# A change to a kernel

A Trainium2 kernel in raw Bass. Each change is traced through the code before it is run; then its result is given, and at the end why.

## The inputs

The reference program's inputs, by name, type and shape:

~~~text
L0_attn_x: float32 [4, 512, 256]
L0_attn_Wx: float32 [512, 256]
L0_attn_Wz: float32 [512, 256]
L0_attn_WB: float32 [8192, 256]
L0_attn_WC: float32 [8192, 256]
L0_attn_Wdt: float32 [64, 256]
L0_attn_Wlam: float32 [64, 256]
L0_attn_Wth: float32 [4096, 256]
L0_attn_A_log: float32 [64]
L0_attn_Bn_w: float32 [128]
L0_attn_Cn_w: float32 [128]
L0_attn_B_bias: float32 [64, 128]
L0_attn_C_bias: float32 [64, 128]
L0_attn_Wout: float32 [256, 512]
L0_ffn_Wr: float32 [64, 256]
L0_ffn_Wg: float32 [64, 256, 96]
L0_ffn_Wu: float32 [64, 256, 96]
L0_ffn_Wd: float32 [64, 96, 256]
~~~

## The kernel

This version passes the check below. Parts that the changes do not touch are left out, as marked.

~~~python
from contextlib import ExitStack
import numpy as np
import concourse.bass as bass
from concourse import mybir
F32 = mybir.dt.float32
F32R = mybir.dt.float32r
ALU = mybir.AluOpType
ACT = mybir.ActivationFunctionType
AX_X = mybir.AxisListType.X
P = 128
BATCH, SEQ, D = 4, 512, 256
KD = D // P
NE, NI, TOPK = 64, 96, 8
GE = 4
GT = GE * NI // P
NG = NE // GE
GW = 3 * GT * D
PIECE = GW // GT
NT = NG * GT
TT = SEQ // P
LAG = 2
NH, HP, NS = 64, 8, 128
NP = NH // 2
CL = 64
NC = SEQ // CL
DIN = NH * HP
KI = DIN // P
UN = 4
PW = 2 * HP
ROWW = 2 * SEQ + NC
BCW, THW = 4 * KD * P, KD * P
EPS_LN, EPS_NORM = 1e-5, 1e-6
MAGIC = 12582912.0
TWO_PI = 6.283185
class Event:
    unit = 1
    def __init__(self, all_events, ctx, nc, name, ahead=0):
        self.sem, self.ahead = ctx.enter_context(nc.semaphore(name)), 1 + ahead
        all_events.append(self)
    def give_ahead(self, eng):
        eng.sem_inc(self.sem, self.ahead)
    def wait(self, eng, count):
        if isinstance(count, int) and count + self.ahead <= 1:
            return
        eng.wait_ge(self.sem, count * self.unit + self.ahead)
    def hold(self, eng, count):
        self.wait(eng, count)
        eng.nop(nofuse=True)
    def mark(self, ins):
        ins.then_inc(self.sem, self.unit)
class Arrival(Event):
    unit = 16
def split_matmul(e, dst, pairs, start, stop):
    n, c, ins = len(pairs) * 3, 0, None
    for (ah, al), (mh, ml) in pairs:
        for a, m in ((ah, mh), (al, mh), (ah, ml)):
            ins = e.matmul(dst, a, m, start=start and c == 0, stop=stop and c == n - 1,
                           skip_group_check=not (start and stop))
            c += 1
    return ins
def build(nc, x_in, w_ffn, w_router, w_bc, w_th, w_x, w_z, w_dtl, w_dth, a_log, w_out, bias_in, norm_w_in,
          sel_ffn_in, ident_in, cst_in, out):
    with ExitStack() as ctx:
        events = []
        def ev(name, ahead=0):
            return Event(events, ctx, nc, name, ahead)
        def arr(name):
            return Arrival(events, ctx, nc, name)
        def sb_in(c):
            return lambda name, shape, dt=F32: c.enter_context(nc.sbuf_tensor(name, shape, dt))
        bank = [ctx.enter_context(nc.psum_tensor(f"bank{i}", [P, SEQ], F32)) for i in range(8)]
        sb = sb_in(ctx)
        xT = sb("xT", [P, KD, SEQ])
        xn = sb("xn", [P, KD, SEQ + 2])
        xh, xl = sb("xh", [P, KD, SEQ], F32R), sb("xl", [P, KD, SEQ], F32R)
        xc, sq = sb("xc", [P, KD, SEQ]), sb("sq", [P, KD, SEQ])
        std, rstd = sb("std", [P, TT]), sb("rstd", [P, TT])
        eps_ln, eps_nm, magic, half_pi = (sb(n, [P, 1]) for n in ("eps_ln", "eps_nm", "magic", "half_pi"))
        mean_w = sb("mean_w", [P, P])
        zero_w = sb("zero_w", [P, P], F32R)
        ident = sb("ident", [P, P])
        wr_sb = sb("wr_sb", [P, KD, NE])
        CST = {}
# ... lines 84 to 88 left out
        cst = sb("cst", [P, at_col])
        constant = lambda n: cst[:, CST[n][0]:CST[n][0] + CST[n][1]]
        row_sel = sb("row_sel", [P, P], F32R)
        one_hot = sb("one_hot", [P, P + 6], F32R)
# ... lines 93 to 95 left out
            sel_raw = sb("sel_raw", [2 * GE, GT, P])
            lmax, wsum, wrec = sb("lmax", [P, TT]), sb("wsum", [P, TT]), sb("wrec", [P, TT])
            lg, ex, rest, wsel, comb = (sb(n, [P, TT, NE]) for n in ("lg", "ex", "rest", "wsel", "comb"))
            top = sb("top", [P, TT, TOPK])
            comb_h, comb_l = sb("comb_h", [NE, SEQ], F32R), sb("comb_l", [NE, SEQ], F32R)
            comb_rows = [sb(f"comb_rows{i}", [2 * GE, SEQ], F32R) for i in range(2)]
            w_raw = [sb(f"w_raw{i}", [P, GW]) for i in range(2)]
            w_hi = [sb(f"w_hi{i}", [P, GW], F32R) for i in range(2)]
            w_lo = [sb(f"w_lo{i}", [P, GW], F32R) for i in range(2)]
            sg, h1, hf = ([sb(f"{n}{i}", [P, SEQ]) for i in range(2)] for n in ("sg", "h1_", "hf"))
            h_hi = [sb(f"h_hi{i}", [P, SEQ], F32R) for i in range(3)]
            h_lo = [sb(f"h_lo{i}", [P, SEQ], F32R) for i in range(3)]
        comb_dram = nc.dram_tensor("comb_dram", [NE, 2, SEQ], F32R, kind="Internal").ap().bitcast(F32)
        attn_ctx = ctx
        sb = sb_in(attn_ctx)
        xbc = [sb(f"xbc{i}", [P, 4, SEQ]) for i in range(4)]
        rot = [sb(f"rot{i}", [P, 4, SEQ]) for i in range(2)]
        tmp = sb("tmp", [P, 4, SEQ])
        sn, cs = ([sb(f"{n}{i}", [P, SEQ]) for i in range(2)] for n in ("sn", "cs"))
        ths, turns, nfr = (sb(n, [P, SEQ]) for n in ("ths", "turns", "nfr"))
        sqt = sb("sqt", [P, 2, SEQ])
        sqs = sb("sqs", [P, 2, SEQ])
        sq_hi, sq_lo = sb("sq_hi", [P, 2, SEQ], F32R), sb("sq_lo", [P, 2, SEQ], F32R)
        btr = sb("btr", [P, 2, SEQ])
        x1, x2 = sb("x1", [P, NH, TT, HP]), sb("x2", [P, NH, TT, HP])
# ... lines 121 to 140 left out
        rc_in, rc, rc_hi, rc_lo = sb("rc_in", [P, 32]), sb("rc", [P, 32]), sb("rc_hi", [P, 32], F32R), sb("rc_lo", [P, 32], F32R)
        dks = [xc[:, i, :] for i in range(2)]
        m1, m2 = sq[:, 0, :], sq[:, 1, :]
        one, cum = sb("one", [P, 1]), sb("cum", [P, SEQ])
# ... lines 145 to 162 left out
        row_dram = nc.dram_tensor("row_dram", [NP, 4, ROWW], F32R, kind="Internal").ap().bitcast(F32)
        rr_dram = [nc.dram_tensor(f"rr_dram{i}", [2, 8, SEQ], F32R, kind="Internal").ap().bitcast(F32) for i in range(2)]
        a_const, a_x, a_out = arr("a_const"), arr("a_x"), arr("a_out")
        a_wraw = [arr(f"a_wraw{i}") for i in range(2)]
        a_combw, a_comb = arr("a_combw"), [arr(f"a_comb{i}") for i in range(2)]
        e_init, e_phase = ev("e_init"), ev("e_phase")
        e_mean, e_xc, e_sq, e_var, e_std, e_rstd, e_xn, e_xh, e_xl = (
            ev(n) for n in "e_mean e_xc e_sq e_var e_std e_rstd e_xn e_xh e_xl".split())
        e_lg, e_sub, e_ex, e_chain, e_comb, e_ct, e_ch, e_cl = (
            ev(n) for n in "e_lg e_sub e_ex e_chain e_comb e_ct e_ch e_cl".split())
        e_hz = ev("e_hz")
        e_g, e_u, e_cb, e_down = ev("e_g"), ev("e_u"), ev("e_cb", 2 * GT), ev("e_down")
        e_silu, e_h1, e_h = ev("e_silu", 2), ev("e_h1", 2), ev("e_h", 2)
        e_hh, e_hl = ev("e_hh", LAG), ev("e_hl", LAG)
        e_wA, e_wP = ev("e_wA"), ev("e_wP")
        PHASES = 3
        def end_phase(e, n):
            e_phase.mark(e.drain())
            e_phase.hold(e, 5 * (n + 1))
        def ln_pe(e, r):
            for k in range(KD):
                ins = e.matmul(bank[2][:, :], mean_w[:, :], xT[:, k, :], start=k == 0, stop=k == KD - 1)
            e_mean.mark(ins)
            e_sq.wait(e, r + 1)
            for t in range(TT):
                for k in range(KD):
                    ins = e.matmul(bank[3][:, t:t + 1], sq[:, k, t * P:(t + 1) * P], mean_w[:, 0:1], start=k == 0, stop=k == KD - 1)
            e_var.mark(ins)
            e_rstd.wait(e, r + 1)
            for t in range(TT):
                ins = e.matmul(bank[2][:, t * P:(t + 1) * P], rstd[:, t:t + 1].to_broadcast([P, P]), ident[:, :], start=True, stop=True)
            e_rb.mark(ins)
        e_rb = ev("e_rb")
        def ln_dve(e, r, between):
            e_mean.wait(e, r + 1)
            for k in range(KD):
                ins = e.tensor_tensor(xc[:, k, :], xT[:, k, :], bank[2][:, :], ALU.subtract)
            e_xc.mark(ins)
            between()
            e_std.wait(e, r + 1)
            e_rstd.mark(e.reciprocal(rstd[:, :], std[:, :]))
            e_rb.wait(e, r + 1)
            for k in range(KD):
                e_xn.mark(e.tensor_tensor(xn[:, k, 0:SEQ], xc[:, k, :], bank[2][:, :], ALU.mult))
            for k in range(KD):
                e_xh.wait(e, KD * r + k + 1)
                e_xl.mark(e.tensor_tensor(xl[:, k, :], xn[:, k, 0:SEQ], xh[:, k, :].bitcast(F32), ALU.subtract))
        def ln_act(e, r, between):
            e_xc.wait(e, r + 1)
            e_sq.mark(e.activation(sq[:, :, :], xc[:, :, :], ACT.Square))
            e_var.wait(e, r + 1)
            e_std.mark(e.activation(std[:, :], bank[3][:, 0:TT], ACT.Sqrt, bias=eps_ln[:, 0:1]))
            between()
            for k in range(KD):
                e_xn.wait(e, KD * r + k + 1)
                e_xh.mark(e.activation(xh[:, k, :], xn[:, k, 0:SEQ], ACT.Copy))
        lgb, ctb = bank[6], bank[7]
        def router_pe(e, f, r):
            e_xn.wait(e, KD * (r + 1))
            for t in range(TT):
                for k in range(KD):
                    ins = e.matmul(lgb[:, t * NE:(t + 1) * NE], xn[:, k, t * P:(t + 1) * P], wr_sb[:, k, :],
                                   start=k == 0, stop=k == KD - 1)
            e_lg.mark(ins)
        def comb_pe(e, f):
            e_comb.hold(e, f + 1)
            for t in range(TT):
                ins = e.transpose(ctb[0:NE, t * P:(t + 1) * P], comb[:, t, :], ident[:, :])
            e_ct.mark(ins)
        CHAIN = 9
        def router_dve(e, f):
            n = [0]
            def step(ins):
                e_chain.mark(ins)
                n[0] += 1
                e_chain.hold(e, f * CHAIN + n[0])
            logits = lgb[:, 0:TT * NE].rearrange("p (t n) -> p t n", t=TT)
            wide = lambda a: a[:, :].unsqueeze(2).to_broadcast([P, TT, NE])
            e_lg.wait(e, f + 1)
            step(e.tensor_reduce(lmax[:, :], logits, AX_X, ALU.max))
            e_sub.mark(e.tensor_tensor(lg[:, :, :], logits, wide(lmax), ALU.subtract))
            e_ex.hold(e, f + 1)
            for t in range(TT):
                ins = e.max(top[:, t, :], ex[:, t, :])
            step(ins)
            for t in range(TT):
                step(e.match_replace(rest[:, t, :], top[:, t, :], ex[:, t, :], -1.0))
            step(e.scalar_tensor_tensor(wsel[:, :, :], rest[:, :, :], 0.0, ex[:, :, :], ALU.is_lt, ALU.mult))
            step(e.tensor_reduce(wsum[:, :], wsel[:, :, :], AX_X, ALU.add))
            step(e.reciprocal(wrec[:, :], wsum[:, :]))
            assert n[0] == CHAIN
            e_comb.mark(e.tensor_tensor(comb[:, :, :], wsel[:, :, :], wide(wrec), ALU.mult))
        def comb_dve(e, f):
            e_ch.wait(e, f + 1)
            e_cl.mark(e.tensor_tensor(comb_l[:, :], ctb[0:NE, :], comb_h[:, :].bitcast(F32), ALU.subtract))
        def router_act(e, f):
            e_sub.wait(e, f + 1)
            e_ex.mark(e.activation(ex[:, :, :], lg[:, :, :], ACT.Exp))
        def comb_act(e, f):
            e_ct.wait(e, f + 1)
            e_ch.mark(e.activation(comb_h[:, :], ctb[0:NE, :], ACT.Copy))
        def router_sp(e, f):
            e_ch.hold(e, f + 1)
            a_combw.mark(e.dma_start(comb_dram[:, 0, :], comb_h[:, :].bitcast(F32)))
            e_cl.hold(e, f + 1)
            a_combw.mark(e.dma_start(comb_dram[:, 1, :], comb_l[:, :].bitcast(F32)))
            a_combw.hold(e, 2 * (f + 1))
        DOWNS = NT + LAG
        SPLITS = NG * GT
# ... lines 272 to 275 left out
        def each_group(e, f, body):
            for g in range(2):
                body(g, f * NG + g, 0, True, False)
            with e.Fori(1, NG // 2 - 1) as it:
                for g in range(2):
                    body(g, f * NG + it * 2 + g, it, False, False)
            for g in range(2):
                body(g, f * NG + NG - 2 + g, NG // 2 - 1, False, True)
        def ffn_pe(e, f):
            e_hz.wait(e, f + 1)
            for m in range(KD):
                e.matmul(bank[m][:, :], zero_w[:, :], xh[:, 0, :], start=True, stop=False, skip_group_check=True)
            def down(i):
                for m in range(KD):
                    ins = split_matmul(e, bank[m][:, :],
                                       [((wd(w_hi[i // GT], i % GT, m), wd(w_lo[i // GT], i % GT, m)),
                                         (h_hi[i % 3][:, :], h_lo[i % 3][:, :]))], False, False)
                e_down.mark(ins)
            def group(g, G, it, first, last):
                def gate_up(i):
                    T = G * GT + i
                    s = (g * GT + i) % 2
                    e_silu.wait(e, T + 1 - 2)
                    e_g.mark(split_matmul(e, bank[2 + s][:, :],
                                          [((wg(w_hi[g], k, i), wg(w_lo[g], k, i)), (xh[:, k, :], xl[:, k, :]))
                                           for k in range(KD)], True, True))
                    e_h1.wait(e, T + 1 - 2)
                    e_u.mark(split_matmul(e, bank[4 + s][:, :],
                                          [((wu(w_hi[g], k, i), wu(w_lo[g], k, i)), (xh[:, k, :], xl[:, k, :]))
                                           for k in range(KD)], True, True))
                for i in range(GT):
                    T = G * GT + i
                    s = (g * GT + i) % 2
                    if i == 0:
                        e_wP.wait(e, GT * G + 2)
                    if i == LAG:
                        e_wP.wait(e, GT * G + 3)
                    if first and g == 0:
                        if i == 0:
                            gate_up(0)
                            gate_up(1)
                            comb_pe(e, f)
                            for n in range(LAG):
                                down(2 * GT - LAG + n)
                        if i == 2:
                            gate_up(2)
                    else:
                        gate_up(i)
                    if i == 0:
                        a_comb[g].wait(e, f * (NG // 2) + it + 1)
                    e_h.wait(e, T + 1 - 2)
                    e_cb.mark(e.matmul(bank[6 + s][:, :], sel[:, i, :], comb_rows[g][:, :], start=True, stop=True))
                    if not (first and g == 0 and i < LAG):
                        e_hl.wait(e, T + 1 - LAG)
                        down((g * GT + i - LAG) % (2 * GT))
            each_group(e, f, group)
            for j in range(LAG):
                e_hl.wait(e, (f + 1) * NT - LAG + j + 1)
                down(2 * GT - LAG + j)
        def ffn_start_act(e, f):
            a_wraw[0].wait(e, f * (NG // 2) + 1)
            for i in range(GT):
                e_wA.mark(e.activation(piece(w_hi[0], i), piece(w_raw[0], i), ACT.Copy))
        def ffn_act(e, f):
            def silu(T, s):
                e_g.wait(e, T + 1)
                e_h1.wait(e, T + 1 - 2)
                e_silu.mark(e.activation(sg[s][:, :], bank[2 + s][:, :], ACT.Silu))
            def group(g, G, it, first, last):
                for i in range(GT):
                    T = G * GT + i
                    s = (g * GT + i) % 2
                    tau = (it * 2 + g) * GT + i
                    if first and g == 0 and i < 2:
                        if i == 0:
                            silu(T, 0)
                            silu(T + 1, 1)
                            comb_act(e, f)
                    else:
                        silu(T, s)
                    e_h.wait(e, T + 1)
                    e_down.wait(e, f * DOWNS + tau)
                    e_hh.mark(e.activation(h_hi[(g * GT + i) % 3][:, :], hf[s][:, :], ACT.Copy))
                    if last and g:
                        continue
                    nx = 1 - g
                    a_wraw[nx].wait(e, f * (NG // 2) + it + 1 + g)
                    if i < 2:
                        e_u.wait(e, GT * G)
                    else:
                        e_down.wait(e, f * DOWNS + (it * 2 + g) * GT + LAG)
                    e_wA.mark(e.activation(piece(w_hi[nx], i), piece(w_raw[nx], i), ACT.Copy))
            each_group(e, f, group)
        def ffn_pool(e, f):
            def lo(s, i):
                e_wP.mark(e.tensor_tensor(piece(w_lo[s], i), piece(w_raw[s], i), piece(w_hi[s], i).bitcast(F32), ALU.subtract))
            for i in range(GT):
                e_wA.wait(e, f * SPLITS + i + 1)
                lo(0, i)
            def group(g, G, it, first, last):
                if not (last and g):
                    for i in range(GT):
                        e_wA.wait(e, GT * (G + 1) + i + 1)
                        lo(1 - g, i)
            each_group(e, f, group)
        def ffn_start_dve(e, f):
            for m in range(KD):
                for i in range(GT - LAG, GT):
                    e.memset(wd(w_hi[1], i, m).bitcast(F32), 0.0)
                    e.memset(wd(w_lo[1], i, m).bitcast(F32), 0.0)
            for sl in range(3 - LAG, 3):
                e.memset(h_hi[sl][:, :].bitcast(F32), 0.0)
                ins = e.memset(h_lo[sl][:, :].bitcast(F32), 0.0)
            e_hz.mark(ins)
        def ffn_dve(e, f):
            def group(g, G, it, first, last):
                for i in range(GT):
                    T = G * GT + i
                    s = (g * GT + i) % 2
                    e_silu.wait(e, T + 1)
                    e_u.wait(e, T + 1)
                    e_h1.mark(e.tensor_tensor(h1[s][:, :], sg[s][:, :], bank[4 + s][:, :], ALU.mult))
                    if first and g == 0 and i == 0:
                        comb_dve(e, f)
                    e_cb.wait(e, T + 1)
                    e_h1.wait(e, T + 1)
                    e_h.mark(e.tensor_tensor(hf[s][:, :], h1[s][:, :], bank[6 + s][:, :], ALU.mult))
                    e_hh.wait(e, T + 1)
                    e_hl.mark(e.tensor_tensor(h_lo[(g * GT + i) % 3][:, :], hf[s][:, :],
                                              h_hi[(g * GT + i) % 3][:, :].bitcast(F32), ALU.subtract))
            each_group(e, f, group)
            e_down.wait(e, (f + 1) * DOWNS)
            for m in range(KD):
                e.scalar_tensor_tensor(xT[:, m, :], bank[m][:, :], 0.5, xT[:, m, :], ALU.mult, ALU.add)
        def ffn_load_sp(e, f):
            for g in range(2):
                a_wraw[g].mark(e.dma_start(w_raw[g][:, :], w_ffn[g]))
        def ffn_sp(e, f):
            def group(g, G, it, first, last):
                e_cb.wait(e, GT * (G - 1))
                n = it * 2 + g
                src = comb_dram[n * GE:(n + 1) * GE] if last else comb_dram[bass.ds(n * GE, GE), :, :]
                a_comb[g].mark(e.dma_start(comb_rows[g][:, :].bitcast(F32), src.rearrange("n h t -> (n h) t")))
                if not last:
                    e_wP.wait(e, GT * (G + 1))
                    a_wraw[g].mark(e.dma_start(w_raw[g][:, :], w_ffn[bass.ds(n + 2, 1), :, :].rearrange("a p c -> (a p) c")))
            each_group(e, f, group)
        a_r1, a_r2, a_roww = arr("a_r1"), arr("a_r2"), arr("a_roww")
# ... lines 424 to 436 left out
        W = [bank[4], bank[5], bank[6], bank[7]]
        XBANK = [bank[0], bank[1]]
        SSB, YB = bank[2], bank[3]
        pair_w = lambda w, i, k: w[:, (i * KD + k) * P:(i * KD + k + 1) * P]
        xpair = [(xh[:, k, :], xl[:, k, :]) for k in range(KD)]
        y4 = lambda a: a.rearrange("p (k h d) -> p k h d", k=NC, h=2 * UN)
        xbanks = [bank[3], W[3], W[0], W[1]]
        def prep_pe(e, b):
            def inner(t):
                for k in range(KD):
                    ins = e.matmul(xbanks[t][:, :], xn[:, k, t * P:(t + 1) * P], wx_sb[:, k, :], start=k == 0, stop=k == KD - 1)
                e_p2.mark(ins)
# ... lines 449 to 507 left out
        PREP_STEPS = 10
# ... lines 509 to 516 left out
            def step(ins):
                e_pd.mark(ins)
                n[0] += 1
                e_pd.wait(e, b * PREP_STEPS + n[0])
# ... lines 521 to 565 left out
        def attn_load_sp(e, b):
            for s in range(2):
                a_th[s].mark(e.dma_start(th_raw[s][:, :], w_th[s]))
                a_wb[s].mark(e.dma_start(wb_raw[s][:, :], w_bc[s]))
            for dst, src in ((wx_sb, w_x), (wdtl_sb, w_dtl), (wdth_sb, w_dth),
                             (bias, bias_in), (norm_w, norm_w_in), (neg_a, a_log)):
                a_aw.mark(e.dma_start(dst[:], src))
        def early_sp(e, b):
            e_tP.hold(e, b * NP + 1)
            a_th[0].mark(e.dma_start(th_raw[0][:, :], w_th[2]))
            for i in range(2):
                e_bP.hold(e, b * NP + 1 + i)
                a_wb[i].mark(e.dma_start(wb_raw[i][:, :], w_bc[2 + i]))
        def attn_start_act(e, b):
            st_act(e, b * NP, 0, b * (NP // 2) + 1)
            sb_act(e, b * NP, 0, b * (NP // 2) + 1)
            sb_act(e, b * NP + 1, 1, b * (NP // 2) + 1)
# ... lines 583 to 597 left out
        def T_pe(e, m, j):
            e_tP.wait(e, m + 1)
            e_bt.wait(e, 2 * (m - 2))
            e_th.mark(split_matmul(e, W[2][:, :], [((pair_w(th_hi[j % 2], 0, k), pair_w(th_lo[j % 2], 0, k)), xpair[k])
                                                   for k in range(KD)], True, True))
            e_H.wait(e, m - 2)
            r = slice(32 * (j % 4), 32 * (j % 4) + 4)
            e_dtb.mark(e.matmul(W[3][:, :], row_sel[r, :], rows[r, 0:SEQ], start=True, stop=True))
        def T_dve1(e, m, j):
            e_ths.wait(e, m + 1)
            e_dtb.wait(e, m + 1)
            e_nfr.wait(e, m)
            e_tu.mark(e.tensor_tensor(turns[:, :], ths[:, :], W[3][:, :], ALU.mult))
            e_tu.wait(e, m + 1)
            e_cum.mark(e.tensor_tensor_scan(cum[:, :], ones, turns[:, :], 0.0, ALU.mult, ALU.add))
        def T_dve2(e, m, j):
            e_rnd.wait(e, m + 1)
            e_cs.wait(e, m)
            e_cum.wait(e, m + 1)
            e_nfr.mark(e.scalar_tensor_tensor(nfr[:, :], rnd[:, :], MAGIC, cum[:, :], ALU.subtract, ALU.subtract))
        def T_act1(e, m, j):
            e_th.wait(e, m + 1)
            e_tu.wait(e, m)
            e_cs.wait(e, m)
            e_ths.mark(e.activation(ths[:, :], W[2][:, :], ACT.Copy, scale=float(1 / (2 * np.pi))))
        def T_act2(e, m, j):
            e_cum.wait(e, m + 1)
            e_nfr.wait(e, m)
            e_rnd.mark(e.activation(rnd[:, :], cum[:, :], ACT.Identity, bias=magic[:, 0:1]))
        def T_act3(e, m, j):
            e_nfr.wait(e, m + 1)
            e_t.wait(e, 2 * (m - 1))
            e_afr.mark(e.activation(afr[:, :], nfr[:, :], ACT.Abs))
            e.activation(sn[j % 2][:, :], nfr[:, :], ACT.Sin, scale=-TWO_PI)
            e_afr.wait(e, m + 1)
            e_cs.mark(e.activation(cs[j % 2][:, :], afr[:, :], ACT.Sin, scale=-TWO_PI, bias=half_pi[:, 0:1]))
        def A_pe(e, m, j, parts=range(4)):
            if parts[0] == 0:
                e_bP.wait(e, m + 1)
            for i in parts:
                e_X.wait(e, 4 * m + i - 1)
                e_pj.mark(split_matmul(e, XBANK[i % 2][:, :],
                                       [((pair_w(wb_hi[j % 2], i, k), pair_w(wb_lo[j % 2], i, k)), xpair[k])
                                        for k in range(KD)], True, True))
        def ss_pe(e, m, j):
            if j % 2 == 0:
                e_sr.wait(e, m // 2 if isinstance(m, int) else m >> 1)
            for ty in range(2):
                e_sql.wait(e, 2 * m + ty + 1)
                c = (j % 2) * 2 + ty
                for part in (sq_hi, sq_lo):
                    ins = e.matmul(SSB[:, :], one_hot[:, 6 - 2 * c:6 - 2 * c + P], part[:, ty, :],
                                   start=c == 0 and part is sq_hi, stop=c == 3 and part is sq_lo, skip_group_check=True)
                e_ssm.mark(ins)
        def A_act(e, m, j, parts=range(4)):
            if parts[0] == 0:
                e_t.wait(e, 2 * (m - 3))
            for i in parts:
                e_pj.wait(e, 4 * m + i + 1)
                e.activation(xbc[j % 4][:, i, :], XBANK[i % 2][:, :], ACT.Copy)
                if i % 2 == 0:
                    e_sqs.wait(e, 2 * m + i // 2)
                e_X.mark(e.activation(sqt[:, i % 2, :], XBANK[i % 2][:, :], ACT.Square))
        def A_pool(e, m, types=range(2)):
            for ty in types:
                e_X.wait(e, 4 * m + 2 * ty + 2)
                e_sql.wait(e, 2 * (m - 1) + ty + 1)
                e_sqs.mark(e.tensor_tensor(sqs[:, ty, :], sqt[:, 0, :], sqt[:, 1, :], ALU.add))
        def sq_act(e, m, types=range(2)):
            for ty in types:
                e_sqs.wait(e, 2 * m + ty + 1)
                e_ssm.wait(e, 2 * (m - 1) + ty + 1)
                e_sqh.mark(e.activation(sq_hi[:, ty, :], sqs[:, ty, :], ACT.Copy))
        def sq_pool(e, m, types=range(2)):
            for ty in types:
                e_sqh.wait(e, 2 * m + ty + 1)
                e_sql.mark(e.tensor_tensor(sq_lo[:, ty, :], sqs[:, ty, :], sq_hi[:, ty, :].bitcast(F32), ALU.subtract))
        e_sqh, e_sql = ev("e_sqh"), ev("e_sql", 2)
        def split_act(e, s, m, evA, free, arrival, raw, hi, n):
            arrival[s].wait(e, n)
            free()
            evA.mark(e.activation(hi[s][:, :], raw[s][:, :], ACT.Copy))
        def sb_act(e, m, j, cnt):
            a_wb[j % 2].wait(e, cnt)
            e_pj.wait(e, 4 * (m - 1))
            e_bA.mark(e.activation(wb_hi[j % 2][:, :], wb_raw[j % 2][:, :], ACT.Copy))
        def sb_pool(e, m, j):
            e_bA.wait(e, m + 1)
            e_bP.mark(e.tensor_tensor(wb_lo[j % 2][:, :], wb_raw[j % 2][:, :], wb_hi[j % 2][:, :].bitcast(F32), ALU.subtract))
        def st_act(e, m, j, cnt):
            a_th[j % 2].wait(e, cnt)
            e_th.wait(e, m - 1)
            e_tA.mark(e.activation(th_hi[j % 2][:, :], th_raw[j % 2][:, :], ACT.Copy))
        def st_pool(e, m, j):
            e_tA.wait(e, m + 1)
            e_tP.mark(e.tensor_tensor(th_lo[j % 2][:, :], th_raw[j % 2][:, :], th_hi[j % 2][:, :].bitcast(F32), ALU.subtract))
        def R_act(e, gm):
            e_ssm.wait(e, 4 * (gm + 1))
            a_r1.wait(e, gm)
            e_sr.mark(e.activation(stdr[:, :], SSB[0:8, :], ACT.Sqrt, scale=1.0 / NS, bias=eps_nm[0:8, 0:1]))
        def R_dve(e, gm):
            a_r1.wait(e, gm + 1)
            a_r2.wait(e, 2 * gm)
            e_rc.mark(e.reciprocal(rc[:, :], rc_in[:, :]))
            e_rc.wait(e, 2 * gm + 1)
            e_rc.mark(e.tensor_copy(rc_hi[:, :], rc[:, :]))
            e_rc.wait(e, 2 * gm + 2)
            e_rl.mark(e.tensor_tensor(rc_lo[:, :], rc[:, :], rc_hi[:, :].bitcast(F32), ALU.subtract))
        e_rc = ev("e_rc")
        def R_sp(e, gm, par, cnt):
            e_sr.hold(e, gm + 1)
            e_rl.hold(e, gm)
            a_r1.mark(e.dma_start(rc_in[:, :], stdr[:, :].rearrange("r (c w) -> r c w", w=32)))
            e_rl.hold(e, gm + 1)
            for hl, src in ((0, rc_hi), (1, rc_lo)):
                dst = rr_dram[par][hl].rearrange("r (c w) -> (r c) w", w=32)
                a_r2.mark(e.dma_start(dst, src[:, :].bitcast(F32)))
            a_r2.hold(e, 2 * (gm + 1))
            e_rC.hold(e, 2 * (gm - 1))
            for a in range(2):
                src = rr_dram[par].rearrange("h (g a) t -> a h g t", a=2)[a]
                a_rr[par].mark(e.dma_start(rrow[32 * par + 2 * a:32 * par + 2 * a + 2, :, :].bitcast(F32), src))
        def F_pe(e, n, j, cnt):
            par = (j // 2) % 2
            if j % 2 == 0:
                a_rr[par].wait(e, 2 * cnt)
            e_M.wait(e, n - 1)
            r = slice(32 * par, 32 * par + 4)
            for ty, evt in ((0, e_rB), (1, e_rC)):
                evt.mark(e.matmul(W[ty][:, :], row_sel[r, :], rrow[r, (j % 2) * 2 + ty, :], start=True, stop=True))
        def F_pe2(e, n, j, with_T):
            e_ths.wait(e, n + 2 if with_T else n + 1)
            r = slice(32 * j, 32 * j + 4)
            e_aB.mark(e.matmul(W[2][:, :], row_sel[r, :], rows[r, SEQ:2 * SEQ], start=True, stop=True))
        def F_dve1(e, n, j):
            e_X.wait(e, 4 * (n + 1))
            for ty, src, dst in ((0, e_rB, e_xb), (1, e_rC, e_xcc)):
                src.wait(e, n + 1)
                for i in (2 * ty, 2 * ty + 1):
                    ins = e.scalar_tensor_tensor(xbc[j][:, i, :], xbc[j][:, i, :], norm_w[:, i:i + 1], W[ty][:, :], ALU.mult, ALU.mult)
                dst.mark(ins)
        def F_dve2(e, n, j):
            p2, dk = j % 2, dks[j % 2]
            e_aB.wait(e, n + 1)
            e_M.wait(e, n - 1)
            e_D.mark(e.tensor_tensor_scan(dk, constant("shift_mask"), W[2][:, :], 0.0, ALU.add, ALU.mult))
            e_D.wait(e, n + 1)
            e_xp.wait(e, n + 1)
            e_S.wait(e, n - 1)
            dend = dk.rearrange("p (c w) -> p c w", w=CL)[:, :, CL - 1:CL].to_broadcast([P, 2 * TT, PW])
            e_xw.mark(e.scalar_tensor_tensor(xwp[p2][:, :].rearrange("p (c w) -> p c w", w=PW), dend, constant("last_row"),
                                             x1p[j][:, :].rearrange("p (c w) -> p c w", w=PW), ALU.add, ALU.mult))
# ... lines 750 to 762 left out
        def F_pool(e, n, j, types):
            R = rot[j % 2]
            for ty in types:
                e_t.wait(e, 2 * n + ty + 1)
                e.tensor_tensor(R[:, 2 * ty, :], R[:, 2 * ty, :], tmp[:, 2 * ty, :], ALU.subtract)
                ins = e.tensor_tensor(R[:, 2 * ty + 1, :], R[:, 2 * ty + 1, :], tmp[:, 2 * ty + 1, :], ALU.add)
            if ty == 1:
                e_R.mark(ins)
        def XP_pool(e, n, j, q):
            e_Y.wait(e, n - 3)
            mask = constant("chunk_mask").rearrange("p (c k d) -> p c k d", c=2 * TT, k=2)
            for dst, src in ((x1p, x1), (x2p, x2)):
                v = src[:, bass.ds(2 * q, 2) if not isinstance(q, int) else slice(2 * q, 2 * q + 2), :, :]
                v = v.rearrange("p a t d -> p (a t) d").unsqueeze(2).to_broadcast([P, 2 * TT, 2, HP])
                ins = e.tensor_tensor(dst[j % 4][:, :].rearrange("p (c k d) -> p c k d", c=2 * TT, k=2), v, mask, ALU.mult)
            e_xp.mark(ins)
        def K1_pe(e, p, j, with_F, with_T):
            R = rot[j % 2]
# ... lines 781 to 798 left out
        def K_act(e, p, j):
            for eo in range(2):
                e_bte.wait(e, 2 * p + eo + 1)
                e_S.wait(e, p)
                e_bt.mark(e.activation(btr[:, eo, :], W[1 + eo][:, :], ACT.Copy))
        def K_dve1(e, p, j):
            e_G.wait(e, p + 1)
            e_D.wait(e, p + 1)
            e_Y.wait(e, p)
            half, dk = slice(0, SEQ // 2), dks[j % 2]
            for a in range(2):
                g, c = W[3 if a == 0 else 0][:, half], slice(a * SEQ // 2, (a + 1) * SEQ // 2)
                e.tensor_tensor(m1[:, c], g, dk[:, c], ALU.mult)
                ins = e.tensor_tensor(m2[:, c], g, constant("diag_mask")[:, c], ALU.mult)
            e_M.mark(ins)
        def K2_pe(e, p, j):
# ... lines 815 to 818 left out
            S = W[3]
# ... lines 820 to 828 left out
        def K_dve2(e, p, j):
            e_S.wait(e, p + 1)
            e_Y.wait(e, p)
            v = lambda a: a.rearrange("p (c k) -> p c k", k=NC)[:, :, 1:NC]
            e_sm.mark(e.tensor_tensor(v(st_in[:, :]), v(W[3][:, 0:256]),
                                      constant("head_mask").rearrange("p (c k) -> p c k", k=NC - 1), ALU.mult))
            e_sm.wait(e, p + 1)
            e_H.mark(e.tensor_tensor_scan(st[:, :], W[3][:, 256:512], st_in[:, :], 0.0, ALU.mult, ALU.add))
        def Y_pe(e, p, j, yev):
# ... lines 838 to 840 left out
            c16 = slice(PW * j, PW * j + PW)
            c4 = lambda a: a.rearrange("p (c k d) -> p c k d", k=2, d=HP)
            for a in range(2):
                for t in range(TT):
# ... lines 845 to 853 left out
        def Y_dve(e, p, q4, n):
# ... lines 855 to 857 left out
            else:
                dec, cols = decay_t[CL:P, :, bass.ds(q4, UN), :], bass.ds(q4 * PW, UN * PW)
            dec = dec.rearrange("p k q a -> p k (q a)").unsqueeze(3).to_broadcast([CL, NC, 2 * UN, HP])
            e_ym.mark(e.tensor_tensor(y4(ytmp), y4(YB[CL:P, :]), dec, ALU.mult))
            e_ym.wait(e, n + 1)
            for h in range(2):
                of = lambda a: a.rearrange("p (t h w) -> p t h w", t=TT, h=2)[:, :, h, :]
                ins = e.tensor_tensor(ysb[h * CL:(h + 1) * CL, :, cols], of(ytmp), of(YB[0:CL, :]), ALU.add)
            e_yev.mark(ins)
        e_ym = ev("e_ym")
        def turn(eng, e, b, it, first, last):
            N, Q = b * NP + it * UN, it * UN
            NB = NP // UN
            for j in range(UN):
                n, q, p = N + j, Q + j, N + j - 1
                jp = (j - 1) % UN
                T = not (last and j == UN - 1)
                A = not last or j == 0
                SS = not last or j <= 1
                RG = j % 2 == 1 and not (last and j == 3)
                K = not (first and j == 0)
                gm = b * (NP // 2) + it * 2 + j // 2
                if eng == "pe":
                    if first and j == 1:
                        e_D.wait(e, n)
                    if T:
                        a_rows[(j + 1) % 4].wait(e, b * NB + it + 1 + (j == 3))
                        T_pe(e, n + 1, j + 1)
                    F_pe(e, n, j, b * NB + it + 1)
                    if A:
                        A_pe(e, n + 3, j + 3, [0])
                    F_pe2(e, n, j, T)
                    if A:
                        A_pe(e, n + 3, j + 3, [1])
                    if SS:
                        ss_pe(e, n + 2, j)
                    if K:
                        K1_pe(e, p, jp, True, T)
                    if A:
                        A_pe(e, n + 3, j + 3, [2])
                    if K:
                        K2_pe(e, p, jp)
                    if A:
                        A_pe(e, n + 3, j + 3, [3])
                    if K:
                        Y_pe(e, p, jp, b * NB + it)
                elif eng == "act":
                    if T:
# ... lines 906 to 908 left out
                    if not (last and j >= 2):
                        st_act(e, n + 2, j, b * (NP // 2) + it * 2 + 2 + j // 2)
                    if A:
                        A_act(e, n + 3, j + 3, [0])
                    if not last:
                        sb_act(e, n + 4, j, b * (NP // 2) + it * 2 + 3 + j // 2)
                    if T:
                        T_act2(e, n + 1, j + 1)
# ... lines 917 to 964 left out
                elif eng == "sp":
                    if not (last and j >= 2):
                        e_S.hold(e, n - 1)
                        s = (j + 2) % 4
                        src = row_dram[q + 2] if isinstance(q, int) else row_dram[bass.ds(q + 2, 1)].rearrange("a r w -> (a r) w")
                        a_rows[s].mark(e.dma_start(rows[32 * s:32 * s + 4, :].bitcast(F32), src))
                    if not (last and j >= 1):
                        e_tP.hold(e, n + 2)
                        src = w_th[q + 3] if isinstance(q, int) else w_th[bass.ds(q + 3, 1)].rearrange("a p w -> (a p) w")
                        a_th[(j + 1) % 2].mark(e.dma_start(th_raw[(j + 1) % 2][:, :], src))
                    if not last:
                        e_bP.hold(e, n + 3)
                        src = w_bc[q + 4] if isinstance(q, int) else w_bc[bass.ds(q + 4, 1)].rearrange("a p w -> (a p) w")
                        a_wb[j % 2].mark(e.dma_start(wb_raw[j % 2][:, :], src))
                    if RG:
                        R_sp(e, gm + 1, (j // 2 + 1) % 2, b * NB + it + 1)
        def pairs(eng, e, b):
            N, NB = b * NP, NP // UN
            G = b * (NP // 2)
            if eng == "pe":
                e_p3.wait(e, 3 * b + 3)
                e_x12.wait(e, b + 1)
                a_rows[0].wait(e, b * NB + 1)
                T_pe(e, N, 0)
                e_tu.wait(e, N + 1)
            elif eng == "act":
                R_act(e, G)
                st_act(e, N + 1, 1, G + 1)
                A_act(e, N + 2, 2)
                sb_act(e, N + 3, 1, G + 2)
                T_act1(e, N, 0)
                T_act2(e, N, 0)
                T_act3(e, N, 0)
                sq_act(e, N + 2, [0])
            elif eng == "pool":
                st_pool(e, N, 0)
                sb_pool(e, N, 0)
                sb_pool(e, N + 1, 1)
                A_pool(e, N)
                sb_pool(e, N + 2, 0)
                sq_pool(e, N)
                A_pool(e, N + 1)
                sq_pool(e, N + 1)
                e_x12.wait(e, b + 1)
                XP_pool(e, N, 0, 0)
                st_pool(e, N + 1, 1)
                A_pool(e, N + 2)
                sb_pool(e, N + 3, 1)
                sq_pool(e, N + 2, [0])
            elif eng == "dve":
                T_dve1(e, N, 0)
                T_dve2(e, N, 0)
                R_dve(e, G)
            elif eng == "sp":
                R_sp(e, G, 0, b * NB + 1)
            turn(eng, e, b, 0, True, False)
            with e.Fori(1, NB - 1) as it:
                turn(eng, e, b, it, False, False)
            turn(eng, e, b, NB - 1, False, True)
            if eng == "sp":
                e_t.hold(e, 2 * (N + NP - 3))
                a_tw.mark(e.dma_start(wz_sb, w_z))
                a_tw.mark(e.dma_start(wo_sb, w_out))
            p, j = N + NP - 1, UN - 1
            if eng == "pe":
                K1_pe(e, p, j, False, False)
                K2_pe(e, p, j)
                Y_pe(e, p, j, 0)
            elif eng == "act":
                K_act(e, p, j)
            elif eng == "dve":
                K_dve1(e, p, j)
                K_dve2(e, p, j)
                Y_dve(e, p, NP - UN, b * NB + NB - 1)
        def tail_pe(e, b):
            a_tw.wait(e, 2 * (b + 1))
            for f in range(KI):
                for k in range(KD):
                    ins = e.matmul(bank[4 + f][:, :], wz_sb[:, k, f * P:(f + 1) * P], xn[:, k, 0:SEQ], start=k == 0, stop=k == KD - 1)
                e_z.mark(ins)
            e_yev.wait(e, (b + 1) * (NP // UN))
            for f in range(KI):
                for t in range(TT):
                    ins = e.transpose(bank[f][:, t * P:(t + 1) * P], ysb[:, t, f * P:(f + 1) * P], ident[:, :])
                e_yT.mark(ins)
            e_gt.wait(e, KI * (b + 1))
            for m in range(KD):
                for f in range(KI):
                    ins = e.matmul(bank[4 + m][:, :], wo_sb[:, f, m * P:(m + 1) * P], gated[:, f, :], start=f == 0, stop=f == KI - 1)
                e_o.mark(ins)
        def tail_act(e, b):
            e_Y.wait(e, (b + 1) * NP)
            for f in range(KI):
                e_z.wait(e, KI * b + f + 1)
                e_sz.mark(e.activation(silu_z[:, f, :], bank[4 + f][:, :], ACT.Silu))
        def tail_dve(e, b):
            for f in range(KI):
                e_sz.wait(e, KI * b + f + 1)
                e_yT.wait(e, KI * b + f + 1)
                e_gt.mark(e.tensor_tensor(gated[:, f, :], silu_z[:, f, :], bank[f][:, :], ALU.mult))
            for m in range(KD):
                e_o.wait(e, KD * b + m + 1)
                e.tensor_tensor(xT[:, m, :], xT[:, m, :], bank[4 + m][:, :], ALU.add)
        NCONST = 4
        block = ctx.enter_context(nc.Block())
        def give_ahead(e, n):
            for v in events[n::5]:
                v.give_ahead(e)
        @block.tensor
        def _(e):
            give_ahead(e, 0)
            a_const.wait(e, NCONST)
            e_init.wait(e, 3)
            with e.Fori(0, BATCH) as b:
                a_x.wait(e, b + 1)
                ln_pe(e, 3 * b)
                router_pe(e, 2 * b, 3 * b)
                e_xl.wait(e, KD * (3 * b + 1))
                ffn_pe(e, 2 * b)
                end_phase(e, PHASES * b)
                ln_pe(e, 3 * b + 1)
                e_xn.wait(e, KD * (3 * b + 2))
                prep_pe(e, b)
                pairs("pe", e, b)
                tail_pe(e, b)
                end_phase(e, PHASES * b + 1)
                ln_pe(e, 3 * b + 2)
                router_pe(e, 2 * b + 1, 3 * b + 2)
                e_xl.wait(e, KD * (3 * b + 3))
                ffn_pe(e, 2 * b + 1)
                end_phase(e, PHASES * b + 2)
        @block.scalar
        def _(e):
            give_ahead(e, 1)
            a_const.wait(e, NCONST)
            e.activation(sel[:, :, :], sel_raw[:, :, :], ACT.Copy)
            e.activation(one_hot[:, :], constant("one_hot"), ACT.Copy)
            e_init.mark(e.activation(row_sel[:, :], constant("row_sel"), ACT.Copy))
            e_init.wait(e, 3)
            with e.Fori(0, BATCH) as b:
                ln_act(e, 3 * b, lambda: ffn_start_act(e, 2 * b))
                router_act(e, 2 * b)
                ffn_act(e, 2 * b)
                end_phase(e, PHASES * b)
                ln_act(e, 3 * b + 1, lambda: attn_start_act(e, b))
                prep_act(e, b)
                pairs("act", e, b)
                tail_act(e, b)
                end_phase(e, PHASES * b + 1)
                ln_act(e, 3 * b + 2, lambda: ffn_start_act(e, 2 * b + 1))
                router_act(e, 2 * b + 1)
                ffn_act(e, 2 * b + 1)
                end_phase(e, PHASES * b + 2)
        @block.gpsimd
        def _(e):
            give_ahead(e, 2)
            e.memset(zero_w[:, :].bitcast(F32), 0.0)
            e.memset(mean_w[:, :], 1.0 / D)
            e.memset(xn[:, :, SEQ:], 0.0)
            e.memset(eps_nm[:, :], EPS_NORM)
            e.memset(magic[:, :], MAGIC)
            e.memset(half_pi[:, :], float(np.pi / 2))
            e_init.mark(e.memset(eps_ln[:, :], EPS_LN))
            with e.Fori(0, BATCH) as b:
                ffn_pool(e, 2 * b)
                end_phase(e, PHASES * b)
                pairs("pool", e, b)
                end_phase(e, PHASES * b + 1)
                ffn_pool(e, 2 * b + 1)
                end_phase(e, PHASES * b + 2)
        @block.vector
        def _(e):
            give_ahead(e, 3)
            e_init.mark(e.memset(top[:, :, :], 0.0))
            with e.Fori(0, BATCH) as b:
                ln_dve(e, 3 * b, lambda: ffn_start_dve(e, 2 * b))
                router_dve(e, 2 * b)
                ffn_dve(e, 2 * b)
                end_phase(e, PHASES * b)
                ln_dve(e, 3 * b + 1, lambda: None)
                a_aw.wait(e, 6 * (b + 1))
                prep_dve(e, b)
                pairs("dve", e, b)
                tail_dve(e, b)
                end_phase(e, PHASES * b + 1)
                ln_dve(e, 3 * b + 2, lambda: ffn_start_dve(e, 2 * b + 1))
                router_dve(e, 2 * b + 1)
                ffn_dve(e, 2 * b + 1)
                end_phase(e, PHASES * b + 2)
        @block.sync
        def _(e):
            give_ahead(e, 4)
            a_const.mark(e.dma_start(sel_raw[:, :, :], sel_ffn_in))
            a_const.mark(e.dma_start(ident[:, :], ident_in))
            a_const.mark(e.dma_start(wr_sb[:, :, :], w_router))
            a_const.mark(e.dma_start(cst[:, :], cst_in))
            e_init.wait(e, 3)
            with e.Fori(0, BATCH) as b:
                a_out.wait(e, b)
                a_x.mark(e.dma_start(xT[:, :, :], x_in[bass.ds(b, 1), :, :, :].rearrange("a p k t -> (a p) k t")))
                ffn_load_sp(e, 2 * b)
                router_sp(e, 2 * b)
                ffn_sp(e, 2 * b)
                end_phase(e, PHASES * b)
                attn_load_sp(e, b)
                early_sp(e, b)
                prep_sp(e, b)
                pairs("sp", e, b)
                end_phase(e, PHASES * b + 1)
                ffn_load_sp(e, 2 * b + 1)
                router_sp(e, 2 * b + 1)
                ffn_sp(e, 2 * b + 1)
                end_phase(e, PHASES * b + 2)
                a_out.mark(e.dma_start(out[bass.ds(b, 1), :, :, :].rearrange("a p k t -> (a p) k t"), xT[:, :, :]))
            a_out.wait(e, BATCH)
def feature_major(w):
    return np.ascontiguousarray(w.reshape(-1, P, w.shape[1]).transpose(1, 0, 2))
def arrays_of(a):
    x = a["L0_attn_x"].transpose(0, 2, 1).reshape(BATCH, KD, P, SEQ).transpose(0, 2, 1, 3)
    groups = []
    for n in range(NG):
        s = slice(n * GE, (n + 1) * GE)
        g, u = (a[w][s].transpose(1, 0, 2).reshape(KD, P, GT * P).transpose(1, 0, 2).reshape(P, -1)
                for w in ("L0_ffn_Wg", "L0_ffn_Wu"))
        d = a["L0_ffn_Wd"][s].reshape(GT, P, D).transpose(1, 0, 2).reshape(P, -1)
        groups.append(np.concatenate([g, u, d], axis=1))
    def tiles(w, eo):
        w = w.reshape(NP, 2, -1, eo, D).transpose(0, 3, 4, 1, 2).reshape(NP, eo, KD, P, P)
        return w.transpose(0, 3, 1, 2, 4)
    bc = np.concatenate([tiles(a["L0_attn_WB"], 2), tiles(a["L0_attn_WC"], 2)], axis=2).reshape(NP, P, BCW)
    th = tiles(a["L0_attn_Wth"], 1).reshape(NP, P, THW)
    per_row = lambda v: v.reshape(NP, 2, NS // 2, 2).transpose(1, 2, 0, 3).reshape(P, NP, 2)
    bias = np.concatenate([per_row(a["L0_attn_B_bias"]), per_row(a["L0_attn_C_bias"])], axis=2)
    nw = np.concatenate([np.tile(a[w].reshape(NS // 2, 2), (2, 1)) for w in ("L0_attn_Bn_w", "L0_attn_Cn_w")], axis=1)
    by_parity = lambda v: v.reshape(NP, 2, -1).transpose(1, 0, 2).reshape(NH, -1)
    sel = np.zeros((2 * GE, GT, P), np.float32)
    for i in range(GT):
# ... lines 1202 to 1215 left out
    arrays = {
        "x_in": x,
        "w_ffn": np.stack(groups),
        "w_router": feature_major(a["L0_ffn_Wr"].T),
# ... lines 1220 to 1234 left out
def kernel(**inputs):
    import concourse.bacc as bacc
    from concourse.bass_utils import run_bass_kernel_spmd
    arrays = arrays_of({k: np.asarray(v) for k, v in inputs.items()})
    nc = bacc.Bacc("TRN2", target_bir_lowering=False, num_devices=1)
    args = [nc.dram_tensor(n, v.shape, mybir.dt.from_np(v.dtype), kind="ExternalInput").ap() for n, v in arrays.items()]
    out = nc.dram_tensor("out_x", (BATCH, P, KD, SEQ), F32, kind="ExternalOutput").ap()
    build(nc, *args, out)
    r = run_bass_kernel_spmd(nc, [arrays], core_ids=[0])
    got = r.results[0]["out_x"]
    return np.ascontiguousarray(got.transpose(0, 3, 2, 1).reshape(BATCH, SEQ, D))
~~~

## The check

Each version is built for the chip and then run in the instruction-level simulator with its race detector on. The run must end, and the outputs must be finite and agree with the reference within bounds. A version can fail by a data race, a semaphore race, a deadlock, NaN or inf, wrong values, a read of memory that it has not written, or a refusal by the build. The simulator fills memory that was never written with NaN and refuses most reads of bytes that still belong to an earlier tile.

## Change 1, to the kernel above

~~~diff
--- before.py
+++ after.py
@@ -105,6 +105,8 @@
             sg, h1, hf = ([sb(f"{n}{i}", [P, SEQ]) for i in range(2)] for n in ("sg", "h1_", "hf"))
             h_hi = [sb(f"h_hi{i}", [P, SEQ], F32R) for i in range(3)]
             h_lo = [sb(f"h_lo{i}", [P, SEQ], F32R) for i in range(3)]
+            x_first = sb("x_first", [P, KD, SEQ])
+            x_last = sb("x_last", [P, KD, SEQ])
         comb_dram = nc.dram_tensor("comb_dram", [NE, 2, SEQ], F32R, kind="Internal").ap().bitcast(F32)
         attn_ctx = ctx
         sb = sb_in(attn_ctx)
@@ -179,9 +181,9 @@
         def end_phase(e, n):
             e_phase.mark(e.drain())
             e_phase.hold(e, 5 * (n + 1))
-        def ln_pe(e, r):
+        def ln_pe(e, r, x=xT):
             for k in range(KD):
-                ins = e.matmul(bank[2][:, :], mean_w[:, :], xT[:, k, :], start=k == 0, stop=k == KD - 1)
+                ins = e.matmul(bank[2][:, :], mean_w[:, :], x[:, k, :], start=k == 0, stop=k == KD - 1)
             e_mean.mark(ins)
             e_sq.wait(e, r + 1)
             for t in range(TT):
@@ -193,10 +195,10 @@
                 ins = e.matmul(bank[2][:, t * P:(t + 1) * P], rstd[:, t:t + 1].to_broadcast([P, P]), ident[:, :], start=True, stop=True)
             e_rb.mark(ins)
         e_rb = ev("e_rb")
-        def ln_dve(e, r, between):
+        def ln_dve(e, r, between, x=xT):
             e_mean.wait(e, r + 1)
             for k in range(KD):
-                ins = e.tensor_tensor(xc[:, k, :], xT[:, k, :], bank[2][:, :], ALU.subtract)
+                ins = e.tensor_tensor(xc[:, k, :], x[:, k, :], bank[2][:, :], ALU.subtract)
             e_xc.mark(ins)
             between()
             e_std.wait(e, r + 1)
@@ -387,7 +389,7 @@
                 e.memset(h_hi[sl][:, :].bitcast(F32), 0.0)
                 ins = e.memset(h_lo[sl][:, :].bitcast(F32), 0.0)
             e_hz.mark(ins)
-        def ffn_dve(e, f):
+        def ffn_dve(e, f, x_from, x_to):
             def group(g, G, it, first, last):
                 for i in range(GT):
                     T = G * GT + i
@@ -406,7 +408,7 @@
             each_group(e, f, group)
             e_down.wait(e, (f + 1) * DOWNS)
             for m in range(KD):
-                e.scalar_tensor_tensor(xT[:, m, :], bank[m][:, :], 0.5, xT[:, m, :], ALU.mult, ALU.add)
+                e.scalar_tensor_tensor(x_to[:, m, :], bank[m][:, :], 0.5, x_from[:, m, :], ALU.mult, ALU.add)
         def ffn_load_sp(e, f):
             for g in range(2):
                 a_wraw[g].mark(e.dma_start(w_raw[g][:, :], w_ffn[g]))
@@ -883,9 +885,9 @@
                     if T:
                         a_rows[(j + 1) % 4].wait(e, b * NB + it + 1 + (j == 3))
                         T_pe(e, n + 1, j + 1)
-                    F_pe(e, n, j, b * NB + it + 1)
                     if A:
                         A_pe(e, n + 3, j + 3, [0])
+                    F_pe(e, n, j, b * NB + it + 1)
                     F_pe2(e, n, j, T)
                     if A:
                         A_pe(e, n + 3, j + 3, [1])
@@ -1012,9 +1014,9 @@
                 sb_pool(e, N + 3, 1)
                 sq_pool(e, N + 2, [0])
             elif eng == "dve":
+                R_dve(e, G)
                 T_dve1(e, N, 0)
                 T_dve2(e, N, 0)
-                R_dve(e, G)
             elif eng == "sp":
                 R_sp(e, G, 0, b * NB + 1)
             turn(eng, e, b, 0, True, False)
@@ -1077,7 +1079,7 @@
             e_init.wait(e, 3)
             with e.Fori(0, BATCH) as b:
                 a_x.wait(e, b + 1)
-                ln_pe(e, 3 * b)
+                ln_pe(e, 3 * b, x_first)
                 router_pe(e, 2 * b, 3 * b)
                 e_xl.wait(e, KD * (3 * b + 1))
                 ffn_pe(e, 2 * b)
@@ -1137,9 +1139,9 @@
             give_ahead(e, 3)
             e_init.mark(e.memset(top[:, :, :], 0.0))
             with e.Fori(0, BATCH) as b:
-                ln_dve(e, 3 * b, lambda: ffn_start_dve(e, 2 * b))
+                ln_dve(e, 3 * b, lambda: ffn_start_dve(e, 2 * b), x_first)
                 router_dve(e, 2 * b)
-                ffn_dve(e, 2 * b)
+                ffn_dve(e, 2 * b, x_first, xT)
                 end_phase(e, PHASES * b)
                 ln_dve(e, 3 * b + 1, lambda: None)
                 a_aw.wait(e, 6 * (b + 1))
@@ -1149,7 +1151,7 @@
                 end_phase(e, PHASES * b + 1)
                 ln_dve(e, 3 * b + 2, lambda: ffn_start_dve(e, 2 * b + 1))
                 router_dve(e, 2 * b + 1)
-                ffn_dve(e, 2 * b + 1)
+                ffn_dve(e, 2 * b + 1, xT, x_last)
                 end_phase(e, PHASES * b + 2)
         @block.sync
         def _(e):
@@ -1160,11 +1162,10 @@
             a_const.mark(e.dma_start(cst[:, :], cst_in))
             e_init.wait(e, 3)
             with e.Fori(0, BATCH) as b:
-                a_out.wait(e, b)
-                a_x.mark(e.dma_start(xT[:, :, :], x_in[bass.ds(b, 1), :, :, :].rearrange("a p k t -> (a p) k t")))
                 ffn_load_sp(e, 2 * b)
                 router_sp(e, 2 * b)
                 ffn_sp(e, 2 * b)
+                a_out.hold(e, b)
                 end_phase(e, PHASES * b)
                 attn_load_sp(e, b)
                 early_sp(e, b)
@@ -1172,10 +1173,12 @@
                 pairs("sp", e, b)
                 end_phase(e, PHASES * b + 1)
                 ffn_load_sp(e, 2 * b + 1)
+                a_x.mark(e.dma_start(x_first[:, :, :], x_in[bass.ds((b + 1) % BATCH, 1), :, :, :].rearrange("a p k t -> (a p) k t")))
                 router_sp(e, 2 * b + 1)
                 ffn_sp(e, 2 * b + 1)
                 end_phase(e, PHASES * b + 2)
-                a_out.mark(e.dma_start(out[bass.ds(b, 1), :, :, :].rearrange("a p k t -> (a p) k t"), xT[:, :, :]))
+                a_out.mark(e.dma_start(out[bass.ds(b, 1), :, :, :].rearrange("a p k t -> (a p) k t"), x_last[:, :, :]))
+            a_x.hold(e, BATCH + 1)
             a_out.wait(e, BATCH)
 def feature_major(w):
     return np.ascontiguousarray(w.reshape(-1, P, w.shape[1]).transpose(1, 0, 2))
~~~

### Trace

1. The hunks in order.
 - Two new SBUF tensors in the FFN block: `x_first` and `x_last`, each `[P, KD, SEQ]` F32, so 2*512*4 = 4096 B per partition.
 - `ln_pe` and `ln_dve` gain a parameter `x=xT`; bank[2] and `xc` are touched.
 - `ffn_dve` gains `x_from`, `x_to`; banks 0 and 1 are read.
 - In `turn`, PE runs `A_pe(..., [0])` ahead of `F_pe`; banks 0, 4, 5 and `e_X`, `e_bP`, `a_rr`, `e_M`, `e_pj`.
 - In `pairs`, DVE runs `R_dve` ahead of `T_dve1`/`T_dve2`; `a_r1`, `e_rc`, `e_rl`, `e_tu`.
 - PE and DVE blocks pass `x_first` to the first norm; the first FFN goes `x_first` to `xT`, the second `xT` to `x_last`.
 - SP: the load at the loop's top and `a_out.wait(e, b)` go; `a_out.hold(e, b)` is added before phase 0 ends; a load of `x_first` with index `(b + 1) % BATCH` is added in phase 2; the output DMA reads `x_last`; `a_x.hold(e, BATCH + 1)` follows the loop.

2. Space. The FFN block grows by 8192 B. Its printed tensors: `w_raw/w_hi/w_lo` 6*9216 = 55296 B, `sg/h1/hf` 12288, `h_hi/h_lo` 12288, comb tensors 8192, routing 5*1024 = 5120, `sel_raw` 1536, about 95 KB in all. The attention tensors that follow outside that indented block start with `xbc` 32768, `rot` 16384, `tmp` 8192, `x1`/`x2` 16384 and go on into unseen lines. The lines that open the block are left out, so no total can be formed; nothing printed shows an overflow.

3. Operands. `x_first` is a matmul moving operand, F32 in SBUF, as `xT` is. The final `scalar_tensor_tensor(x_to[:, m, :], bank[m][:, :], 0.5, x_from[:, m, :], ...)` takes one PSUM input and one SBUF input; the Trainium skill's PSUM page allows at most one tensor input from PSUM for VectorE, and this has one. Legal.

4. The flow of `xT`. It is now first written by the first `ffn_dve` (`x_first` to `xT`), read by `ln_pe(e, 3 * b + 1)` after `end_phase`, updated by `tail_dve`, then read by `ln_pe(e, 3 * b + 2)` and the second `ffn_dve`. Every crossing from a write to a later read has `e_phase.hold(e, 5 * (n + 1))` between. The writes precede the reads.

5. `x_last` against its output DMA. At b=0 DVE writes it in phase 2, `end_phase` orders that before SP's output DMA. At b=1 SP holds `a_out` at count 1 (value 17) before ending phase 3*1+0, so DVE's next write in phase 5 comes after the read. If attention tensors share these bytes, their first writes in phase 1 of that trip also lie behind that hold. At b=0 `a_out.hold(e, 0)` asks `b * 16 + 1`, met by the credit of 1. Closed.

6. Does PE's swap in `turn` create a cycle? First trip, n=N, j=0: `A_pe(n + 3, 3, [0])` waits `e_bP` for N+4, given by `sb_pool(e, N + 3, 1)` in the Pool prologue, and `e_X` at 4(N+3)-1, given by `A_act(e, N + 2, 2)` in the ACT prologue. Neither comes from `F_pe(N)`. `sb_act(e, N + 3, 1)` waits `e_pj` at 4(N+2), from projections of pairs up to N+1. For j=1 in a middle trip, `e_bP` for n+4 comes from splitting pair n+3, whose `sb_act` ran on the previous ACT turn and needs `e_pj` 4(n+2). Last trip: A holds only for j=0, the same counts. The banks differ too: part 0 writes bank 0, `F_pe` writes W[0], W[1], banks 4 and 5. No cycle in printed lines; parts of the ACT turn are left out.

7. DVE's swap in `pairs`. `R_dve(G)` waits `a_r1` at G+1, marked by `R_sp(e, G, ...)` after `e_sr`, marked by `R_act(e, G)`, which is first in the ACT prologue. R_act needs `e_ssm` at 4(G+1). That mark comes from `ss_pe` calls; their first ones are in left-out prep lines or none printed before the loop. PE's prologue then issues `T_pe` and `e_tu.wait(e, N + 1)`, and DVE reaches `T_dve1` after `R_dve`. `R_dve` does not depend on `e_tu` by any printed line. The chain inside `R_dve` keeps its `e_rc` counts 2gm+1, 2gm+2. Left undecided only as to the unseen `prep_pe`.

8. Who writes `x_first` before its first read? PE first runs `a_x.wait(e, b + 1)`: `Arrival` has unit 16 and `self.ahead` = 1, so at b=0 the wait is `wait_ge(a_x, 17)`. At the start `give_ahead` adds 1, and the semaphore stands at 1.

9. Which instruction raises `a_x` to 17? The `a_x.mark` at the top of the loop is removed. The only `a_x.mark` left is in phase 2, after `ffn_load_sp(e, 2 * b + 1)`. Is a load added ahead of the loop? The SP prologue has four `a_const` DMAs and `e_init.wait(e, 3)`, then the `Fori`. The hunk headers show `-1149,7 +1151,7` and `-1160,11 +1162,10`, an offset of +2 both times, so no line was added between `def _(e)` and the cst load, and the hunk itself adds none before the `Fori`. The left-out lines are not in the diff and sit in no engine's start code that marks `a_x`. The final `a_x.hold(e, BATCH + 1)` expects five loads; the loop issues four.

10. Can SP reach the phase 2 load at b=0 while PE waits? SP runs `ffn_load_sp(e, 0)`, whose two DMAs need nothing, then `router_sp(e, 0)`: `e_ch.hold(e, 1)` asks 17 no, unit 1, value 2. `e_ch` is marked by `comb_act`, after `e_ct` from `comb_pe`, which PE issues only after `a_x.wait`. SP stops there. Beyond it, `end_phase(e, 0)` also needs PE's mark among five.

11. The other engines. DVE stops at `e_mean.wait(e, 1)`, marked by `ln_pe` on PE. ACT stops at `e_xc.wait(e, 1)`, marked by DVE. Pool stops at `e_wA.wait(e, 1)`, because ACT's `ffn_start_act` comes after the first norm's waits. All five engines are blocked: PE on `a_x`, which SP would raise, and SP on `e_ch`, which PE would lead to. No schedule avoids it.

12. Could the uninitialised read of `x_first` be met first? No: PE never passes the wait, and DVE reads `x_first` only after `e_mean`. No NaN and no read of unwritten bytes is reached.

13. The fault that is certain and first is the missing load for batch 0: `a_x` stays at 1 while PE needs 17. A run that hangs in the first loop trip is the forecast. The undecided space total and the unseen prep lines rank below it.

Verdict before the run: it deadlocks (chance of passing: 3 in 100).

### Result

The version deadlocked.

~~~text
DeadlockException: Deadlock detected!
simulate(): machine quiescent with 29 timeline(s) still parked — deadlock:
  core 0 I-3555: parked on SemWait { wait: SyncWait { sync_type: semaphore, id: 111, ant_name: Some("e_xc"), wait_mode: sem_ge_reg, wait_value: None, wait_reg: Some("Activation_tmp_3552") }, receive_overhead_ns: 8 }
  core 0 I-5563: parked on SemWait { wait: SyncWait { sync_type: semaphore, id: 137, ant_name: Some("e_wA"), wait_mode: sem_ge_reg, wait_value: None, wait_reg: Some("Pool_tmp_5560") }, receive_overhead_ns: 35 }
  core 0 I-6484: parked on SemWait { wait: SyncWait { sync_type: semaphore, id: 110, ant_name: Some("e_mean"), wait_mode: sem_ge_reg, wait_value: None, wait_reg: Some("DVE_tmp_6481") }, receive_overhead_ns: 7 }
[cut]
~~~

## Trying a fix

Steps 8 to 11 found it: with no load of `x_first` ahead of the loop, PE lacks `a_x` 17. The parked waits on `e_mean` (DVE), `e_xc` (Activation) and `e_wA` (Pool) are step 11's; the message is cut before PE and SP. Batch 0's load must precede SP's `Fori`.

~~~diff
--- before.py
+++ after.py
@@ -1162,4 +1162,5 @@
             a_const.mark(e.dma_start(cst[:, :], cst_in))
             e_init.wait(e, 3)
+            a_x.mark(e.dma_start(x_first[:, :, :], x_in[0]))
             with e.Fori(0, BATCH) as b:
                 ffn_load_sp(e, 2 * b)
~~~

The new load raises `a_x` from 1 to 17, and each trip's phase 2 load supplies the next trip's count; five loads end at 81, which the closing hold asks. Phase barriers separate each reload from the last reads of `x_first`. The build already accepted the space. The risk is a second fault in the swaps in `turn` and `pairs`, which the hang hid and which rest partly on left-out lines; their printed waits look closed. Chance of passing: 87 in 100.

The patched version passed the check.

The pass confirms that the load ahead of `Fori` ends the hang, and that no second fault stops the simulator; the patched version was not run on a chip. It cures the fault and gives up nothing of the change: later batches are still loaded in phase 2. Any place ahead of the `Fori` on SP would serve as well. The swaps in `turn` and `pairs` passed only together with the rest, so neither is proven alone.

## Why change 1 failed

The deciding rule is in the code: a wait needs an increment that does not depend on that wait. Before the change, `a_x.wait(e, b + 1)` was met by the load of batch `b` at the top of the same trip, which SP issued ahead of `router_sp`. A chip would hang too, since the Trainium skill's page on debugging hangs lists unsatisfiable semaphore waits as a cause (not run).

The trace in hindsight. The verdict before the run was right. Steps 8 to 11 decided it, and they hold.

Recounted: 17 for `a_x` at b=0, 2 for the first `e_ch` hold, 8192 B for the two new tensors, 94720 B for the FFN tensors listed in step 2.

Steps 2, 6 and 7 left doubts resting on left-out lines: the space total, the PE swap and the `R_dve` swap. The failing run itself shows that the build accepted the space. The patched version keeps both swaps, and its pass shows that together they neither stop the simulator nor raise a race there.

To carry over. When a load is moved from the top of a loop to prefetch the next trip's data, count the increments available before the first trip's wait, and check that the first load does not sit behind work which needs that wait.
